# A change to a kernel

A Trainium2 kernel in raw Bass. Each change is traced through the code before it is run; then its result is given, and at the end why.

## The inputs

From the reference program:

~~~python
kernel_name = 'mk_decoder_preln_d4_seqx_r8_af9fd2'
~~~

The reference program's inputs, by name, type and shape:

~~~text
x: float32 [4, 256, 128]
ctx_768: float32 [4, 1601, 96]
mask_BxS_bf1: bool [4, 256]
mask_BxS2_bf1: bool [4, 1601]
L0_attn_Wq: float32 [128, 128]
L0_attn_Wk: float32 [128, 128]
L0_attn_Wv: float32 [128, 128]
L0_attn_Wo: float32 [128, 128]
L0_attn_ln_g: float32 [128]
L0_attn_ln_b: float32 [128]
L0_attn_head_scales: float32 [8]
L0_attn_head_dirs: float32 [8, 3]
L0_xattn_Wq: float32 [128, 1024]
L0_xattn_Wk: float32 [96, 1024]
L0_xattn_Wv: float32 [96, 1024]
L0_xattn_Wout: float32 [1024, 128]
L0_xattn_bout: float32 [128]
L0_ffn_w1: float32 [512, 128]
L0_ffn_b1: float32 [512]
L0_ffn_w2: float32 [128, 512]
L0_ffn_b2: float32 [128]
L1_attn_W_qkv: float32 [384, 128]
L1_attn_W_out: float32 [128, 128]
L1_xattn_Wq: float32 [128, 128]
L1_xattn_bq: float32 [128]
L1_xattn_Wk: float32 [96, 128]
L1_xattn_bk: float32 [128]
L1_xattn_Wv: float32 [96, 128]
L1_xattn_bv: float32 [128]
L1_xattn_Wo: float32 [128, 128]
L1_xattn_bo: float32 [128]
L1_ffn_gate_w: float32 [16, 128]
L1_ffn_w1: float32 [16, 128, 512]
L1_ffn_w2: float32 [16, 512, 128]
L2_attn_Wq1: float32 [128, 128]
L2_attn_Wq2: float32 [128, 128]
L2_attn_Wk1: float32 [128, 128]
L2_attn_Wk2: float32 [128, 128]
L2_attn_Wv: float32 [128, 256]
L2_attn_Wc: float32 [256, 128]
L2_attn_lq1: float32 [16, 8]
L2_attn_lk1: float32 [16, 8]
L2_attn_lq2: float32 [16, 8]
L2_attn_lk2: float32 [16, 8]
L2_xattn_Wq: float32 [128, 128]
L2_xattn_Wk: float32 [96, 128]
L2_xattn_Wv: float32 [96, 128]
L2_xattn_W_film_in: float32 [128, 256]
L2_xattn_b_film_in: float32 [256]
L2_xattn_W_film_out: float32 [128, 256]
L2_xattn_b_film_out: float32 [256]
L2_xattn_g_norm_in: float32 [128]
L2_xattn_b_norm_in: float32 [128]
L2_xattn_g_norm_out: float32 [128]
L2_xattn_b_norm_out: float32 [128]
L2_xattn_g_ffn: float32 [128]
L2_xattn_b_ffn: float32 [128]
L2_xattn_W1: float32 [128, 512]
L2_xattn_b1: float32 [512]
L2_xattn_W2: float32 [512, 128]
L2_xattn_b2: float32 [128]
L2_xattn_log_dt: float32 [128]
L2_xattn_A_re: float32 [128, 64]
L2_xattn_A_im: float32 [128, 64]
L2_xattn_C_re: float32 [128, 64]
L2_xattn_C_im: float32 [128, 64]
L2_xattn_D_skip: float32 [128]
L2_xattn_mod_gate: float32 []
L2_ffn_conv_w: float32 [128, 128, 3]
L2_ffn_conv_b: float32 [128]
L2_ffn_wqkv: float32 [384, 128]
L2_ffn_bqkv: float32 [384]
L2_ffn_wo: float32 [128, 128]
L2_ffn_bo: float32 [128]
L2_ffn_ln1_g: float32 [128]
L2_ffn_ln1_b: float32 [128]
L2_ffn_gate_w: float32 [128, 8]
L2_ffn_gate_b: float32 [8]
L2_ffn_w1: float32 [8, 128, 512]
L2_ffn_b1: float32 [8, 512]
L2_ffn_w2: float32 [8, 512, 128]
L2_ffn_b2: float32 [8, 128]
L2_ffn_ln2_g: float32 [128]
L2_ffn_ln2_b: float32 [128]
L3_attn_ln1_w: float32 [128]
L3_attn_ln1_b: float32 [128]
L3_attn_ln2_w: float32 [128]
L3_attn_ln2_b: float32 [128]
L3_attn_modr_w1: float32 [128, 32]
L3_attn_modr_b1: float32 [32]
L3_attn_modr_w2: float32 [32, 1]
L3_attn_modr_b2: float32 [1]
L3_attn_m_in_w: float32 [128, 512]
L3_attn_m_conv_w: float32 [256, 4]
L3_attn_m_conv_b: float32 [256]
L3_attn_m_xproj_w: float32 [256, 33]
L3_attn_m_out_w: float32 [256, 128]
L3_attn_moe_r_w: float32 [128, 8]
L3_attn_moe_r_b: float32 [8]
L3_attn_moe_w1: float32 [8, 128, 512]
L3_attn_moe_b1: float32 [8, 512]
L3_attn_moe_w2: float32 [8, 512, 128]
L3_attn_moe_b2: float32 [8, 128]
L3_xattn_W_d2v: float32 [128, 96]
L3_xattn_b_d2v: float32 [128]
L3_xattn_W_img: float32 [128, 128]
L3_xattn_b_img: float32 [128]
L3_xattn_W_txt: float32 [128, 128]
L3_xattn_b_txt: float32 [128]
L3_xattn_W_att0: float32 [64, 128]
L3_xattn_b_att0: float32 [64]
L3_xattn_W_att1: float32 [64, 128]
L3_xattn_b_att1: float32 [64]
L3_xattn_W_f1: float32 [512, 256]
L3_xattn_b_f1: float32 [512]
L3_xattn_W_f2: float32 [128, 512]
L3_xattn_b_f2: float32 [128]
L3_ffn_ln1_g: float32 [128]
L3_ffn_ln1_b: float32 [128]
L3_ffn_ln2_g: float32 [128]
L3_ffn_ln2_b: float32 [128]
L3_ffn_Wq: float32 [128, 128]
L3_ffn_bq: float32 [128]
L3_ffn_Wk: float32 [128, 128]
L3_ffn_bk: float32 [128]
L3_ffn_Wv: float32 [128, 128]
L3_ffn_bv: float32 [128]
L3_ffn_Wo: float32 [128, 128]
L3_ffn_bo: float32 [128]
L3_ffn_Wr: float32 [128, 8]
L3_ffn_br: float32 [8]
L3_ffn_e_w1: float32 [8, 128, 512]
L3_ffn_e_b1: float32 [8, 512]
L3_ffn_e_w2: float32 [8, 512, 128]
L3_ffn_e_b2: float32 [8, 128]
~~~

## The kernel

This version passes the check below. Parts that the changes do not touch are left out, as marked.

~~~python
from contextlib import ExitStack, contextmanager
import concourse.bass as bass
import numpy as np
from concourse import mybir
F32 = mybir.dt.float32
BF16 = mybir.dt.bfloat16
U8 = mybir.dt.uint8
I32 = mybir.dt.int32
ALU = mybir.AluOpType
ACT = mybir.ActivationFunctionType
X = mybir.AxisListType.X
RADD = bass.bass_isa.ReduceOp.add
RMAX = bass.bass_isa.ReduceOp.max
P = 128
B, S, C = 4, 256, 128
# ... lines 16 to 18 left out
CTX, CD = 1601, 96
JT = (CTX + P - 1) // P
JLAST = CTX - (JT - 1) * P
CHUNKS = [(c, min(512, CTX - c)) for c in range(0, CTX, 512)]
# ... lines 23 to 25 left out
class Core:
    def __init__(self, nc, ctx, dram):
        self.nc, self.ctx, self.dram = nc, ctx, dram
        self.turn = 0
        self.banks = [[ctx.enter_context(nc.semaphore(f"bank{b}_signal{i}")) for i in range(SIGNALS)]
# ... lines 31 to 34 left out
        self.zT = self.sb("z_columns", [P, N])
# ... lines 36 to 48 left out
        self.ps = ctx.enter_context(nc.psum_tensor("banks", [P, 8, 512], F32))
    def sb(self, name, shape, dt=F32, ctx=None):
        return (ctx or self.ctx).enter_context(self.nc.sbuf_tensor(name, shape, dt))
# ... lines 52 to 54 left out
        self.turn = 1 - self.turn
# ... lines 56 to 62 left out
    def loop(self, count):
        with self.nc.Fori(0, count) as i:
            turn = self.turn
# ... lines 66 to 71 left out
        self.engine, self.done, self.n = engine, done, 0
# ... lines 73 to 155 left out
def linear_columns(k, jobs):
    items = [(j, half) for j in jobs for half in range(2)]
    with k.stage() as (block, signal):
        product, by_act, by_dve = signal(), signal(), signal()
        def freed(eng, n):
            m = n - 8
            if m >= 0:
                eng.wait_ge(by_act if m % 2 else by_dve, m // 2 + 1)
# ... lines 164 to 172 left out
        def _(act):
            for n, ((dst, parts, bias, scale, func), half) in enumerate(items):
                if n % 2:
                    act.wait_ge(product, n + 1)
                    act.activation(dst[:, half * 512:(half + 1) * 512], k.ps[0:dst.shape[0], n % 8, :],
                                   func or ACT.Identity, bias=0.0 if bias is None else bias,
                                   scale=scale).then_inc(by_act, 1)
# ... lines 180 to 195 left out
def linear_rows(k, parts, write, width, row=None):
# ... lines 197 to 218 left out
def self_attention(k, ctx_name, qT, kT, v, y, heads, dv, causal=True):
# ... lines 220 to 228 left out
    with ExitStack() as ctx:
# ... lines 230 to 238 left out
        with k.stage() as (block, signal):
            scanned, reduced, turned, shifted, scored, exped, summed, copied, upright, recip, normed = (signal() for _ in range(11))
# ... lines 241 to 254 left out
            def _(pe):
# ... lines 256 to 272 left out
                def score(u):
                    pe.wait_ge(shifted, u + 1)
                    if u:
                        pe.wait_ge(copied, u)
# ... lines 277 to 290 left out
                    mm.then_inc(scored, 1)
                def turn(u):
                    pe.wait_ge(reduced, seen[u])
                    for s in range(len(units[u][2])):
                        mm = pe.transpose(k.ps[:, s, spare], low[:, u % 2, s, :], k.ident[:])
                    mm.then_inc(turned, 1)
# ... lines 297 to 314 left out
                pe.wait_ge(copied, len(units))
# ... lines 316 to 320 left out
            def _(act):
                for u, (b, g, segments) in enumerate(units):
                    act.wait_ge(scored, u + 1)
# ... lines 324 to 328 left out
                    act.copy(yT[:, first:first + n, g, :], k.ps[:, 4:4 + n, spare]).then_inc(copied, 1)
            @block.vector
            def _(dve):
                for u, (b, g, segments) in enumerate(units):
# ... lines 333 to 339 left out
                    if u >= 2:
                        dve.wait_ge(scored, u - 1)
# ... lines 342 to 346 left out
                for t in range(TILES):
# ... lines 348 to 351 left out
                    dve.tensor_tensor(y[:, t], o[:, :, 0:dv], rden[:, t, :, None].broadcast_to([P, heads, dv]), ALU.mult).then_inc(normed, 1)
# ... lines 353 to 369 left out
    return (pad_heads(np.tile(t, (1, 4)).astype(np.float32), d, 1).T for t in (cos, sin))
# ... lines 371 to 375 left out
WEIGHTS = {
    "L0_attn": [
        ("q", P, 2 * P, lambda i: pad_heads(i["L0_attn_Wq"].T, 16, 2)),
        ("q_turned", P, 2 * P, lambda i: pad_heads(turn_halves(i["L0_attn_Wq"].T, 16), 16, 2)),
        ("k", P, 2 * P, lambda i: pad_heads(i["L0_attn_Wk"].T, 16, 2)),
        ("k_turned", P, 2 * P, lambda i: pad_heads(turn_halves(i["L0_attn_Wk"].T, 16), 16, 2)),
        ("v", P, P, lambda i: i["L0_attn_Wv"].T),
        ("o", P, P, lambda i: i["L0_attn_Wo"].T),
# ... lines 384 to 389 left out
    "L2_attn": [
        ("q1", P, 4 * P, lambda i: pad_heads(i["L2_attn_Wq1"], 8, 4)),
# ... lines 392 to 402 left out
ORDER = ["L0_attn", "L0_xattn", "L0_ffn", "L1_attn", "L1_xattn", "L1_ffn",
         "L2_attn", "L2_xattn", "L2_ffn", "L3_attn", "L3_xattn", "L3_ffn"]
def places(table, size):
    at, out = 0, {}
# ... lines 407 to 410 left out
def load_weights(k, layer, ctx):
# ... lines 412 to 415 left out
    with k.stage() as (block, signal):
        here = signal()
        @block.sync
        def _(sp):
            if total:
                sp.dma_start(w[:], k.dram[layer + "_weights"]).then_inc(here, 16)
            if length:
                sp.dma_start(r[:], k.dram[layer + "_rows"].broadcast_to([P, length])).then_inc(here, 16)
            sp.wait_ge(here, 16 * (bool(total) + bool(length)))
    out = {n: w[0:e[1], at:at + e[2]] for n, (at, e) in where.items()}
    out.update({n: r[:, at:at + e[1]] for n, (at, e) in rows.items()})
    return out
def layer0_attention(k):
# ... lines 429 to 434 stand in the diff
        v = k.sb("L0_v", [P, TILES, H, 32], ctx=ctx)
        y = k.sb("L0_y", [P, TILES, H, d], ctx=ctx)
        geo = k.sb("L0_geo", [P, TILES, H, d], ctx=ctx)
        normalise(k, k.x, k.z)
        accumulate(k, k.z)
        normalise(k, k.z, k.z)
# ... lines 441 to 468 left out
def rotate(k, a, turned, w):
    G = a.shape[1]
    with k.stage() as (block, signal):
        own, sined = signal(), signal()
        views = [(g, slice(b * S, (b + 1) * S)) for g in range(G) for b in range(B)]
# ... lines 474 to 496 left out
def value_rows(k, parts, v, heads, d, row=None):
# ... lines 498 to 572 left out
def project_context(k, jobs_T, jobs_rows):
# ... lines 574 to 576 left out
    both = [("T", i) for i in items] + [("rows", r) for r in rows]
    with k.stage() as (block, signal):
        product, by_act, by_dve = signal(), signal(), signal()
        @block.tensor
        def _(pe):
            for n, (kind, item) in enumerate(both):
                if n >= 8:
                    pe.wait_ge(by_act if n % 2 else by_dve, (n - 8) // 2 + 1)
                if kind == "T":
# ... lines 586 to 591 left out
        def take(engine, n):
            kind, item = both[n]
            engine.wait_ge(product, n + 1)
            if kind == "T":
# ... lines 596 to 604 left out
            return write(engine.copy if n % 2 else engine.tensor_copy, j, src.shape[1], o)
        @block.scalar
        def _(act):
            for n in range(1, len(both), 2):
                take(act, n).then_inc(by_act, 1)
# ... lines 610 to 613 left out
WEIGHTS["L0_xattn"] = []
WEIGHTS["L1_xattn"] = [
    ("q", P, P, lambda i: i["L1_xattn_Wq"]),
    ("bq", P, 1, lambda i: col(i["L1_xattn_bq"])),
    ("k", CD, P, lambda i: i["L1_xattn_Wk"]),
    ("bk", P, 1, lambda i: col(i["L1_xattn_bk"])),
    ("v", CD, P, lambda i: i["L1_xattn_Wv"]),
    ("o", P, P, lambda i: i["L1_xattn_Wo"]),
]
ROWS["L0_xattn"] = [("bout", P, "L0_xattn_bout")]
ROWS["L1_xattn"] = [("bv", P, "L1_xattn_bv"), ("bo", P, "L1_xattn_bo")]
ALL = B * CTX
AT = (ALL + P - 1) // P
PARTS = (range(0, 24), range(24, AT))
HALVES = 2
BLOCKS = 8 * HALVES
UNITS = 2 * BLOCKS
# ... lines 631 to 639 stand in the diff
        @block.vector
        def _(dve):
            step = Steps(dve, own)
            for a, high, low in pairs:
                step(dve.tensor_copy(high, a))
                dve.tensor_tensor(low, a, high, ALU.subtract)
def height(j):
    return min(P, ALL - j * P)
def attend_all_places(k, c1, rows1, fold_q, fold_v, bufs):
    ring, top, folded_top, neg, low, spread_top, q1, first_sums, part, y, yT, gap, recip, zeros = bufs
    with k.stage() as (block, signal):
        scored, copied, shifted, exped, summed = (signal() for _ in range(5))
        maxed, half_fold, folded, turned, negated, spread, placed = (signal() for _ in range(7))
        queried, query_placed, lowest, differed, weighed = (signal() for _ in range(5))
# ... lines 654 to 681 stand in the diff
            def spread_out(u):
                pe.wait_ge(negated, u + 1)
                for a in range(4):
                    mm = pe.transpose(k.ps[:, 6, a * P:(a + 1) * P], neg[:, u % 4, a:a + 1].broadcast_to([P, P]), k.ident[:])
                mm.then_inc(spread, 1)
            def values(s):
                u, js = GROUP[s]
                bank = 4 + u % 2
                pe.wait_ge(exped, s + 1)
                if s == FIRST[u]:
                    if u >= 2:
                        pe.wait_ge(combined if u % 2 else evacuated, u // 2)
                    pe.matmul(k.ps[:, bank, 0:4 * CW], zeros[0:1, 0:P], zeros[0:1, 0:4 * CW], start=True, stop=False)
                for i, j in enumerate(js):
                    for a in range(4):
                        mm = pe.matmul(k.ps[:, bank, a * CW:(a + 1) * CW], ring[0:height(j), s % RING, i, a * P:(a + 1) * P],
                                       rows1[0:height(j), j, :], start=False, stop=s == LAST[u] and i == len(js) - 1 and a == 3)
# ... lines 699 to 705 stand in the diff
            def mix(n):
                pe.wait_ge(y_placed, n + 1)
                for a in range(4):
                    mm = pe.matmul(k.ps[:, 7, a * P:(a + 1) * P], yT[:, a * P:(a + 1) * P], fold_v[:, n // 2, :], start=True, stop=True)
                mm.then_inc(mixed, 1)
            query(0)
            for s in range(len(GROUP) + LAG + 3):
# ... lines 713 to 720 stand in the diff
                        mix(u // 2)
                if 0 <= s - LAG - 1 < len(GROUP):
# ... lines 723 to 729 stand in the diff
        def _(act):
            def place(u):
                act.wait_ge(spread, u + 1)
                if u >= 2:
# ... lines 734 to 743 stand in the diff
                full = [j for j in js if height(j) == P]
                ins = act.activation(ring[:, s % RING, 0:len(full), :], ring[:, s % RING, 0:len(full), :], ACT.Exp)
                if len(full) < len(js):
                    r = height(AT - 1)
                    ins = act.activation(ring[0:r, s % RING, len(full), :], ring[0:r, s % RING, len(full), :], ACT.Exp)
                ins.then_inc(exped, 1)
            def take(s):
                js = GROUP[s][1]
                for p in range(2):
                    act.wait_ge(scored, 2 * s + p + 1)
                    if s >= RING:
                        act.wait_ge(summed, s - RING + 1)
                    pair = js[2 * p:2 * p + 2]
                    r = height(pair[-1])
                    act.copy(ring[0:r, s % RING, 2 * p:2 * p + len(pair), :], k.ps[0:r, 2 * p:2 * p + len(pair), :]).then_inc(copied, 1)
            def weigh(n):
                act.wait_ge(differed, n + 1)
                act.activation(gap[:, n % 2], gap[:, n % 2], ACT.Exp).then_inc(weighed, 1)
            def place_rows(n):
                act.wait_ge(y_turned, n + 1)
                if n:
                    act.wait_ge(mixed, n)
                act.copy(yT[:], k.ps[0:CD, 7, :]).then_inc(y_placed, 1)
# ... lines 767 to 773 stand in the diff
                if 0 <= s - LAG < len(GROUP):
                    exponentials(s - LAG)
                if s < len(GROUP):
                    take(s)
# ... lines 778 to 784 stand in the diff
            step = Steps(dve, own)
            made = [0]
            behind = [0, 0]
            def shift(s):
                u, js = GROUP[s]
                dve.wait_ge(placed, u + 1)
                full = [j for j in js if height(j) == P]
                o = ring[:, s % RING, 0:len(full), :]
                ins = dve.tensor_tensor(o, o, spread_top[:, u % 2, None, :].broadcast_to([P, len(full), 512]), ALU.add)
                if len(full) < len(js):
                    r = height(AT - 1)
                    o = ring[0:r, s % RING, len(full), :]
                    ins = dve.tensor_tensor(o, o, spread_top[0:r, u % 2, :], ALU.add)
                ins.then_inc(shifted, 1)
            def maximum(s, p):
                u, js = GROUP[s]
                i = s - FIRST[u]
                pair = js[2 * p:2 * p + 2]
                r, m = height(pair[-1]), len(pair)
                dve.wait_ge(copied, 2 * s + p + 1)
# ... lines 805 to 807 left out
                before = ring[0:r, (s - 1) % RING, 2 * p:2 * p + m, :] if i == 1 else o
                if i > 1:
                    dve.wait_ge(maxed, behind[p])
                dve.tensor_tensor(o, before, ring[0:r, s % RING, 2 * p:2 * p + m, :], ALU.max).then_inc(maxed, 1)
# ... lines 812 to 818 left out
            def greatest(u):
                dve.wait_ge(turned, u + 1)
                dve.tensor_reduce(neg[:, u % 4, :], k.ps[:, 6, :].rearrange("p (a j) -> p a j", a=4), X, ALU.max,
                                  negate=True).then_inc(negated, 1)
# ... lines 823 to 828 left out
            def weight(n, part):
                return gap[:, n % 2, part, :, None].broadcast_to([P, 4, CW])
            def rows(bank):
                return k.ps[:, bank, 0:4 * CW].rearrange("p (a e) -> p a e", a=4)
            def evacuate(n):
                dve.wait_ge(summed, LAST[2 * n] + 1)
                dve.tensor_copy(first_sums[:], rows(4)).then_inc(evacuated, 1)
            def combine(n):
                dve.wait_ge(summed, LAST[2 * n + 1] + 1)
# ... lines 838 to 841 left out
                step.start(dve.tensor_tensor(part[:], first_sums[:], weight(n, 0), ALU.mult))
                step(dve.tensor_tensor(y[:], rows(5), weight(n, 1), ALU.mult))
                step(dve.tensor_tensor(y[:], y[:], part[:], ALU.add))
                step(dve.reciprocal(recip[:], y[:, :, CD]))
                dve.tensor_tensor(y[:, :, 0:CD], y[:, :, 0:CD], recip[:, :, None].broadcast_to([P, 4, CD]), ALU.mult).then_inc(combined, 1)
            def add(n):
                dve.wait_ge(mixed, n + 1)
                xs = k.x[:, 4 * (n % 2):4 * (n % 2) + 4, :].rearrange("p a c -> p (a c)")
                if n >= 2:
                    dve.wait_ge(added, n - 1)
# ... lines 852 to 857 stand in the diff
                        add(u // 2)
                if 0 <= s - LAG < len(GROUP):
                    shift(s - LAG)
# ... lines 861 to 881 stand in the diff
                pe.matmul(k.ps[:, h % 4, 0:CD], heads[:, h, 0, :], heads[:, h, 1, 0:CD], start=True, stop=True).then_inc(product, 1)
                if h >= 4:
                    pe.wait_ge(by_dve, h - 3)
                pe.matmul(k.ps[0:CD, 4 + h % 4, 0:P], heads[:, h, 2, 0:CD], heads[:, h, 3, :], start=True, stop=True).then_inc(product, 1)
        @block.scalar
# ... lines 887 to 893 stand in the diff
                dve.wait_ge(product, 2 * h + 2)
                dve.tensor_copy(fold_v[:, h, :], k.ps[0:CD, 4 + h % 4, 0:P]).then_inc(by_dve, 1)
# ... lines 896 to 925 stand in the diff
        to_columns(k, k.z, k.zT)
        with k.stage() as (block, signal):
# ... lines 928 to 937 stand in the diff
        def _(dve):
            for t in tiles:
                dve.memset(t[:], 0.0)
def split_rows(k, name, jobs, start=0, n=N, beside=None):
    items = [(w, src, bias, scale, parts, c, min(512, n - c)) for w, src, bias, scale, parts in jobs for c in range(0, n, 512)]
    with ExitStack() as ctx:
        whole = k.sb(name + "_whole", [P, 2, 512], ctx=ctx)
        rest = k.sb(name + "_rest", [P, 2, 512], ctx=ctx)
        with k.stage() as (block, signal):
# ... lines 947 to 950 left out
            def _(pe):
                for n, (w, src, _, _, _, c, m) in enumerate(items):
# ... lines 953 to 956 left out
            def _(act):
                def rounded(n):
                    _, _, _, _, parts, c, m = items[n]
                    act.wait_ge(rested, n + 1)
                    act.copy(parts[:, 1, c:c + m], rest[:, n % 2, 0:m]).then_inc(middle, 1)
                for n, (w, src, bias, scale, parts, c, m) in enumerate(items):
# ... lines 963 to 967 left out
                    act.copy(parts[:, 0, c:c + m], whole[:, n % 2, 0:m]).then_inc(high, 1)
# ... lines 969 to 972 left out
            def _(dve):
# ... lines 974 to 977 left out
                for n, (w, src, bias, scale, parts, c, m) in enumerate(items):
# ... lines 979 to 985 left out
def spread_queries(k, parts, queries):
    d = 8
    with k.stage() as (block, signal):
        there, placed = signal(), signal()
        @block.sync
        def _(sp):
# ... lines 992 to 995 left out
            for c, (part, _) in enumerate(PART_PAIRS):
                for r in range(2):
                    at = 16 * c + 8 * r
                    sp.dma_start(own[at:at + d, r], rows[r, part]).then_inc(placed, 16)
            sp.wait_ge(placed, 32 * len(PART_PAIRS))
PART_PAIRS = [(0, 0), (0, 1), (1, 0), (1, 1), (0, 2), (2, 0)]
def clipped_attention(k, b, keys, parts, queries, pick, v, y, nans, bufs):
    H, d, K, LAST = 16, 8, 96, 99
    probs, mx, cols, nm, floor, rden, marks, limit, sums = bufs
# ... lines 1005 to 1007 left out
    here = bass.ds(b * S, S)
    with k.stage() as (block, signal):
        arrived = [signal() for _ in range(H // 2)]
        scanned, reduced, own, shifted, turned, placed, spread, floored = (signal() for _ in range(8))
        scored, exped, clipped, summed, kept = (signal() for _ in range(5))
        upright, normed = signal(), signal()
        @block.sync
        def _(sp):
            for p in range(H // 2):
                for c, (_, part) in enumerate(PART_PAIRS):
                    sp.dma_start(keys[16 * c:16 * c + 16, p, :], parts[16 * p:16 * p + 16, part, :]).then_inc(arrived[p], 16)
# ... lines 1019 to 1021 left out
        def _(pe):
            def scan(h, i):
                if i >= 2:
                    pe.wait_ge(reduced, SCANS * h + i - 1)
                elif h:
                    pe.wait_ge(floored if i else placed, h)
# ... lines 1028 to 1031 left out
            def turn(h):
                pe.wait_ge(shifted, h + 1)
                for it in range(TPB):
                    mm = pe.matmul(k.ps[0:LAST, 4, it * P:(it + 1) * P], cols[:, it, :], k.identb[:], start=True, stop=True)
                mm.then_inc(turned, 1)
            def spread_out(h):
                pe.wait_ge(placed, h + 1)
                pe.matmul(k.ps[:, 5, 0:S], pick[:], queries[:, h, here], start=True, stop=True).then_inc(spread, 1)
            def score(h, g):
# ... lines 1041 to 1047 left out
                mm.then_inc(scored, 1)
# ... lines 1049 to 1088 left out
        def _(act):
# ... lines 1090 to 1095 left out
            for h in range(H):
                for g, js in enumerate(GROUPS1):
                    n = len(GROUPS1) * h + g
                    act.wait_ge(scored, n + 1)
# ... lines 1100 to 1108 left out
        def _(dve):
# ... lines 1110 to 1125 left out
            def place(h):
                dve.wait_ge(turned, h + 1)
                dve.tensor_copy(queries[K:LAST, h, here], k.ps[K:LAST, 4, 0:S]).then_inc(placed, 1)
            def clip(h, g):
# ... lines 1130 to 1133 left out
                js = GROUPS1[g]
# ... lines 1135 to 1169 left out
def layer1_context(k):
    H, d = 16, 8
    LAST = 99
    with ExitStack() as ctx:
# ... lines 1174 to 1194 left out
        bufs = (k.sb("L1x_probs", [P, 2, 4, S], ctx=ctx), k.sb("L1x_maxima", [P, 8], ctx=ctx), cols,
# ... lines 1196 to 1198 left out
        with k.stage() as (block, signal):
            here, own, rows = signal(), signal(), signal()
            @block.sync
            def _(sp):
                sp.dma_start(c_all[:], k.dram["context"].rearrange("b c n -> c b n")).then_inc(here, 16)
                sp.wait_ge(here, 16)
            @block.vector
            def _(dve):
                step = Steps(dve, own)
                dve.tensor_reduce(three[:], k.ident[:, 96:LAST], X, ALU.add).then_inc(rows, 1)
# ... lines 1209 to 1214 left out
                dve.wait_ge(here, 16)
# ... lines 1216 to 1381 left out
def layer1_attention(k):
    H, d, G = 16, 8, 4
    with ExitStack() as ctx:
# ... lines 1385 to 1424 left out
        with k.loop(B) as b:
# ... lines 1426 to 1434 left out
            with k.stage() as (block, signal):
                scored, taken, summed, own, normed = (signal() for _ in range(5))
                @block.tensor
                def _(pe):
                    def score(u):
                        if u >= 2:
                            pe.wait_ge(taken, u - 1)
                        for i in range(2):
                            h = 2 * u + i
                            bank = 2 * (u % 2) + i
                            pe.matmul(k.ps[:, bank, 0:S], kb[:, h // 4, h % 4, 0:P], qb[:, h // 4, :], start=True, stop=True)
                            mm = pe.matmul(k.ps[:, bank, S:S + P], kb[:, h // 4, h % 4, P:S], qb[:, h // 4, P:S], start=True, stop=True)
                        mm.then_inc(scored, 1)
# ... lines 1448 to 1464 left out
                def _(dve):
# ... lines 1466 to 1476 left out
                    for u in range(pairs):
                        dve.wait_ge(scored, u + 1)
# ... lines 1479 to 1503 left out
def experts(k, name, E, xT, gates, acc, b1, func):
    with ExitStack() as ctx:
# ... lines 1506 to 1508 left out
        def load(block, here, slot, e):
            @block.sync
            def _(sp):
                sp.dma_start(w[:, slot].rearrange("p a f d -> p (a f d)"), source[bass.ds(e, 1), :, :].rearrange("o p n -> (o p) n")).then_inc(here, 16)
                sp.wait_ge(here, 16)
# ... lines 1514 to 1827 left out
        before = k.sb("L3a_before", [P, TPB, S], ctx=ctx)
        strict = k.sb("L3a_strictly_before", [P, P], ctx=ctx)
        rank, chosen, at, weight = (k.sb("L3a_" + n, [P, TILES], ctx=ctx) for n in ("rank", "chosen", "position", "weight"))
# ... lines 1831 to 1833 left out
        sp = k.sb("L3a_sp", [P, TILES, 33], ctx=ctx)
# ... lines 1835 to 2009 left out
def best_places(k, w, ct, c_all, hidden):
    H = 4
    with ExitStack() as ctx:
# ... lines 2013 to 2030 left out
        with k.loop(B) as b:
# ... lines 2032 to 2043 left out
            with k.stage() as (block, signal):
                scored, copied, topped, exped, left, weighed, taken, recip, turned, moved, summed, stored = (signal() for _ in range(12))
                @block.tensor
                def _(pe):
# ... lines 2048 to 2070 left out
                    for u, (it, h) in enumerate(units):
                        if u:
                            pe.wait_ge(copied, u)
# ... lines 2074 to 2076 left out
                        mm.then_inc(scored, 1)
# ... lines 2078 to 2081 left out
                def _(act):
                    def copy(u):
                        act.wait_ge(scored, u + 1)
                        if u >= 2:
                            act.wait_ge(topped, u - 1)
                            act.wait_ge(exped, u - 1)
                        act.copy(sc[:, u % 2, :], k.ps[:, 0:4, :].rearrange("p a n -> p (a n)")[:, 0:CTX]).then_inc(copied, 1)
                    def move(it):
                        for i in range(4):
# ... lines 2091 to 2095 left out
                            act.copy(pT[0:r, i % 2, 0:c], k.ps[0:r, 4 + i % 2, 0:c]).then_inc(moved, 1)
# ... lines 2097 to 2132 left out
                def _(dve):
# ... lines 2134 to 2142 left out
                    for u in range(len(units)):
                        dve.wait_ge(copied, u + 1)
# ... lines 2145 to 2190 left out
def filter_spectrum(k, w, spectrum, c_all, seen, hidden):
    full = [P, P, LOW]
    with ExitStack() as ctx:
# ... lines 2194 to 2200 left out
        with k.stage() as (block, signal):
            here, masks, powers, own = (signal() for _ in range(4))
            sines, sined, exps, exped = (signal() for _ in range(4))
            @block.sync
            def _(sp):
                sp.dma_start(tables[:], k.dram["L2s_tables"]).then_inc(here, 16)
                sp.dma_start(seen[:], k.dram["context_mask"]).then_inc(masks, 16)
                sp.dma_start(c_all[:], k.dram["context"].rearrange("b c n -> c b n")).then_inc(here, 16)
                sp.wait_ge(here, 32)
# ... lines 2210 to 2290 left out
        with k.stage() as (block, signal):
            product, copied, spectral = signal(), signal(), signal()
            @block.tensor
            def _(pe):
# ... lines 2295 to 2298 left out
                pe.wait_ge(copied, 4)
# ... lines 2300 to 2306 left out
            def _(dve):
                for i in range(4):
                    dve.wait_ge(product, i + 1)
                    dve.tensor_copy(kt[:, 32 * i:32 * i + 32, :].rearrange("p d a -> p (d a)"), k.ps[0:LOW, i, :]).then_inc(copied, 1)
# ... lines 2311 to 2313 left out
def layer2_context(k):
    with ExitStack() as ctx:
# ... lines 2316 to 2326 left out
        with k.stage() as (block, signal):
            here = signal()
            @block.sync
            def _(sp):
                sp.dma_start(mask[:], k.dram["text_mask"]).then_inc(here, 16)
                sp.wait_ge(here, 16)
            @block.vector
            def _(dve):
                dve.wait_ge(here, 16)
# ... lines 2336 to 2466 left out
def scaled_columns(k, weight, src, dst, scale, bias):
    n = src.shape[1]
    chunks = [(c, min(512, n - c)) for c in range(0, n, 512)]
    with k.stage() as (block, signal):
        product, by_act, by_dve = signal(), signal(), signal()
        @block.tensor
        def _(pe):
            for i, (c, m) in enumerate(chunks):
                if i >= 8:
                    pe.wait_ge(by_act if i % 2 else by_dve, (i - 8) // 2 + 1)
                pe.matmul(k.ps[:, i % 8, 0:m], weight, src[:, c:c + m], start=True, stop=True).then_inc(product, 1)
        @block.scalar
        def _(act):
            for i, (c, m) in enumerate(chunks):
                if i % 2:
                    act.wait_ge(product, i + 1)
                    act.activation(dst[:, c:c + m], k.ps[:, i % 8, 0:m], ACT.Identity, bias=bias, scale=scale).then_inc(by_act, 1)
# ... lines 2484 to 2489 left out
def attend_image(k, b, q1, k1, v1, fused, bufs):
    d = 64
    probs, mx, shift, sums, rden, tmp = bufs
    groups = [range(j, min(j + 4, JT)) for j in range(0, JT, 4)]
    scans = [(it, c, n) for it in range(TPB) for c, n in CHUNKS]
    with k.stage() as (block, signal):
        scanned, reduced, own, shifted, turned, placed = (signal() for _ in range(6))
        scored, exped, summed, kept, upright = (signal() for _ in range(5))
        @block.tensor
        def _(pe):
            def score(g):
# ... lines 2501 to 2506 left out
                mm.then_inc(scored, 1)
# ... lines 2508 to 2513 left out
            for n, (it, c, m) in enumerate(scans):
                if n >= 2:
                    pe.wait_ge(reduced, n - 1)
                pe.matmul(k.ps[:, 4 + n % 2, 0:m], q1[:, it * P:(it + 1) * P], k1[:, c:c + m], start=True, stop=True).then_inc(scanned, 1)
# ... lines 2518 to 2521 left out
            pe.wait_ge(placed, 1)
# ... lines 2523 to 2531 left out
        def _(act):
            act.wait_ge(turned, 1)
            act.copy(q1[d:d + 1, :], k.ps[d:d + 1, 7, 0:S]).then_inc(placed, 1)
            for g, js in enumerate(groups):
                act.wait_ge(scored, g + 1)
# ... lines 2537 to 2542 left out
            act.copy(sums[:], k.ps[0:d + 1, 6, 0:S]).then_inc(kept, 1)
# ... lines 2544 to 2558 left out
def layer3_context(k):
    with ExitStack() as ctx:
# ... lines 2561 to 2569 left out
        with ExitStack() as inner:
            big = k.sb("L3x_big", [P, B * CTX], ctx=inner)
            ints = k.sb("L3x_integers", [P, B * CTX], BF16, ctx=inner)
            with ExitStack() as first:
                vis = k.sb("L3x_visual", [P, B * CTX], ctx=first)
                with k.stage() as (block, signal):
                    here = signal()
                    @block.sync
                    def _(sp):
                        sp.dma_start(big[0:CD, :].rearrange("c (b n) -> c b n", b=B), k.dram["context"].rearrange("b c n -> c b n")).then_inc(here, 16)
                        sp.wait_ge(here, 16)
# ... lines 2581 to 2599 left out
            q1 = k.sb("L3x_q_batch", [P, S], ctx=inner)
            k1 = k.sb("L3x_k", [P, CTX], ctx=inner)
            v1 = k.sb("L3x_v", [P, JT, 65], ctx=inner)
            bufs = (k.sb("L3x_probs", [P, 2, 4, S], ctx=inner), k.sb("L3x_maxima", [P, 2 * len(CHUNKS)], ctx=inner),
# ... lines 2604 to 2624 left out
            for i in range(2):
                to_columns(k, fused, k.zT)
                with k.loop(B) as b:
                    with k.stage() as (block, signal):
                        product, taken, seen, copied = (signal() for _ in range(4))
                        both = joint[:, 2 + i:3 + i]
                        @block.tensor
                        def _(pe):
                            pe.matmul(k.ps[:, 0, 0:S], halves[:], k.zT[:, bass.ds(b * S, S)], start=True, stop=True).then_inc(product, 1)
                            pe.wait_ge(copied, 1)
# ... lines 2635 to 2643 left out
                        def _(act):
                            act.wait_ge(product, 1)
                            act.mul(q1[:], k.ps[:, 0, 0:S], P ** -0.5)
                            for n, (c, m) in enumerate(CHUNKS):
# ... lines 2648 to 2651 left out
                        def _(dve):
                            dve.tensor_copy(qb[:], ints[:, bass.ds(b * CTX, CTX)]).then_inc(copied, 1)
# ... lines 2654 to 2659 left out
                    attend_image(k, b, q1, k1, v1, fused, bufs)
        with ExitStack() as inner:
# ... lines 2662 to 2684 left out
BUILD = {
    "L0_attn": layer0_attention, "L0_xattn": layer0_context, "L1_xattn": layer1_context,
    "L0_ffn": layer0_ffn, "L1_attn": layer1_attention, "L1_ffn": layer1_ffn,
    "L2_attn": layer2_attention, "L2_ffn": layer2_ffn, "L3_attn": layer3_attention, "L3_ffn": layer3_ffn,
    "L2_xattn": layer2_context, "L3_xattn": layer3_context,
}
def streamed(inputs):
    heads = np.zeros((8, P, 4, P), np.float32)
    wq, wk, wv = (inputs[n].reshape(-1, 8, P) for n in ("L0_xattn_Wq", "L0_xattn_Wk", "L0_xattn_Wv"))
    heads[:, :, 0] = wq.transpose(1, 2, 0)
# ... lines 2695 to 2706 stand in the diff
            "L3a_experts": expert_blocks(inputs["L3_attn_moe_w1"], inputs["L3_attn_moe_w2"]),
            "L3f_experts": expert_blocks(inputs["L3_ffn_e_w1"], inputs["L3_ffn_e_w2"])}
def dram_inputs(inputs):
    arrays = {"x": inputs["x"].reshape(TILES, P, C).transpose(1, 0, 2)}
    for layer in ORDER:
        table = WEIGHTS.get(layer)
        if table:
            _, total = places(table, 2)
            block = np.zeros((P, total), np.float32)
            at = 0
            for name, rows, columns, lay in table:
                block[0:rows, at:at + columns] = lay(inputs)
                at += columns
            arrays[layer + "_weights"] = block
        if layer in ROWS:
            arrays[layer + "_rows"] = np.concatenate([inputs[i].reshape(1, -1) for _, _, i in ROWS[layer]], 1)
    arrays.update(streamed(inputs))
    return {n: np.ascontiguousarray(a) for n, a in arrays.items()}
def build_program(nc, dram, out, layers):
    with ExitStack() as ctx:
        k = Core(nc, ctx, dram)
        make_constants(k)
        mark_rows(k)
        with k.stage() as (block, signal):
            here = signal()
            @block.sync
            def _(sp):
# ... lines 2734 to 2741 stand in the diff
            stored = signal()
            @block.sync
            def _(sp):
                sp.dma_start(out, k.x[:]).then_inc(stored, 16)
                sp.wait_ge(stored, 16)
def kernel(**inputs):
    import concourse.bacc as bacc
    from concourse.bass_utils import run_bass_kernel_spmd
    arrays = dram_inputs({n: np.asarray(a) for n, a in inputs.items()})
    nc = bacc.Bacc("TRN2", target_bir_lowering=False, num_devices=1)
    dram = {n: nc.dram_tensor("in_" + n, a.shape, mybir.dt.from_np(a.dtype), kind="ExternalInput").ap()
            for n, a in arrays.items()}
    out = nc.dram_tensor("out_x", (P, TILES, C), F32, kind="ExternalOutput").ap()
    build_program(nc, dram, out, ORDER)
    result = run_bass_kernel_spmd(nc, [{"in_" + n: a for n, a in arrays.items()}], core_ids=[0]).results[0]["out_x"]
    return np.ascontiguousarray(result.transpose(1, 0, 2)).reshape(B, S, C)
~~~

## The check

Each version is built for the chip and then run in the instruction-level simulator with its race detector on. The run must end, and the outputs must be finite and agree with the reference within bounds. A version can fail by a data race, a semaphore race, a deadlock, NaN or inf, wrong values, a read of memory that it has not written, or a refusal by the build. The simulator fills memory that was never written with NaN and refuses most reads of bytes that still belong to an earlier tile. The race detector takes semaphore waits and drains, with what follows from them, as order. Queue order serves between TensorE's matmuls and transposes, except in the row-tile case below; on another engine it does not order a compute instruction's write after an earlier compute instruction's read, whatever the distance. It also counts as data races, when nothing orders them, two engines on one PSUM bank and 32-partition quadrant, reads included; two matmuls from different row tiles of one tiling mode into one bank and quadrant; and two Pool instructions in which different Q7 cores both read or both write the same 16 partitions, the cores being counted from each operand's start partition. A wait on an engine's compute instruction covers its earlier compute instructions. Most reads of SBUF or PSUM bytes last written under another tensor's name are refused, padding included.

## Change 1, to the kernel above

~~~diff
--- before.py
+++ after.py
@@ -429,6 +429,8 @@
     H, d, G = 8, 16, 2
     with ExitStack() as ctx:
         w = load_weights(k, "L0_attn", ctx)
+        if k.context_ahead:
+            k.context_ahead.begin(k)
         raw = [k.sb(f"L0_raw{i}", [P, G, N], ctx=ctx) for i in range(4)]
         q, qt, kk, kt = raw
         direct = [k.sb(f"L0_direct{i}", [P, G, N], ctx=ctx) for i in range(2)]
@@ -631,9 +633,11 @@
 GROUP = [(u, PARTS[u % 2][c:c + 4]) for u in range(UNITS) for c in range(0, len(PARTS[u % 2]), 4)]
 FIRST = [min(s for s, g in enumerate(GROUP) if g[0] == u) for u in range(UNITS)]
 LAST = [max(s for s, g in enumerate(GROUP) if g[0] == u) for u in range(UNITS)]
-LAG = 8
-RING = 10
+LAG = 9
+RING = 11
 CW = CD + 1
+QUERY_AFTER = [sum(LAST[u] + 3 < FIRST[2 * n - 2] + 5 for u in range(UNITS)) for n in range(BLOCKS)]
+TURN_AFTER = [1 + sum(FIRST[2 * n] + 5 <= LAST[u] + 1 for n in range(BLOCKS - 1)) for u in range(UNITS)]
 def split_in_two(k, pairs):
     with k.stage() as (block, signal):
         own = signal()
@@ -654,28 +658,39 @@
         evacuated, own, combined, y_turned, y_placed, mixed, added = (signal() for _ in range(7))
         @block.tensor
         def _(pe):
+            def thrice(n, part):
+                return fold_q[:, n // 2, part, :]
             def query(n):
                 if n >= 3:
                     pe.wait_ge(added, n - 2)
                 if n:
-                    pe.wait_ge(query_placed, n)
-                pe.matmul(k.ps[0:CD, 7, :], fold_q[:, n // 2, :], k.zT[:, (n % 2) * 512:(n % 2 + 1) * 512],
+                    pe.wait_ge(query_placed, 3 * n)
+                if n > 1:
+                    pe.wait_ge(placed, QUERY_AFTER[n])
+                for part, bank in enumerate((7, 6)):
+                    pe.matmul(k.ps[:, bank, :], thrice(n, part), k.zT[:, (n % 2) * 512:(n % 2 + 1) * 512],
+                              start=True, stop=True).then_inc(queried, 1)
+                pe.wait_ge(query_placed, 3 * n + 1)
+                pe.matmul(k.ps[:, 7, :], thrice(n, 2), k.zT[:, (n % 2) * 512:(n % 2 + 1) * 512],
                           start=True, stop=True).then_inc(queried, 1)
             def score(s):
                 u, js = GROUP[s]
                 if s == FIRST[u] and u % 2 == 0:
-                    pe.wait_ge(query_placed, u // 2 + 1)
-                for p in range(2):
-                    if s:
-                        pe.wait_ge(copied, 2 * s - 1 + p)
-                    for i, j in enumerate(js[2 * p:2 * p + 2]):
-                        mm = pe.matmul(k.ps[0:height(j), 2 * p + i, :], c1[:, j * P:j * P + height(j)], q1[:, u // 2 % 2, :],
-                                       start=True, stop=True)
-                    mm.then_inc(scored, 1)
+                    pe.wait_ge(query_placed, 3 * (u // 2 + 1))
+                if s:
+                    pe.wait_ge(copied, 2 * s)
+                for part in range(3):
+                    for i, j in enumerate(js):
+                        r = slice(32 * i, 32 * i + 32)
+                        mm = pe.matmul(k.ps[0:height(j), i, :], c1[r, j // 4, part, 0:height(j)], q1[r, u // 2 % 2, part, :],
+                                       start=part == 0, stop=part == 2)
+                        if part == 2 and (i == 1 or i == len(js) - 1):
+                            mm.then_inc(scored, 1)
             def turn(u):
                 pe.wait_ge(folded, u + 1)
                 if u:
                     pe.wait_ge(placed, u)
+                pe.wait_ge(query_placed, 3 * TURN_AFTER[u])
                 for a in range(4):
                     mm = pe.transpose(k.ps[:, 6, a * P:(a + 1) * P], folded_top[:, a * P:(a + 1) * P], k.ident[:])
                 mm.then_inc(turned, 1)
@@ -699,7 +714,7 @@
                 mm.then_inc(summed, 1)
             def turn_rows(n):
                 pe.wait_ge(combined, n + 1)
-                pe.wait_ge(query_placed, min(n + 3, BLOCKS))
+                pe.wait_ge(query_placed, 3 * min(n + 3, BLOCKS))
                 for a in range(4):
                     mm = pe.transpose(k.ps[0:CD, 7, a * P:(a + 1) * P], y[:, a, 0:CD], k.ident[:])
                 mm.then_inc(y_turned, 1)
@@ -713,8 +728,8 @@
                 if s < len(GROUP):
                     score(s)
                 for u in range(UNITS):
-                    if s == LAST[u] + 1:
-                        turn(u)
+                    if s == LAST[u] + 2:
+                        spread_out(u)
                     if s == FIRST[u] + 5 and u % 2 == 0 and u + 2 < UNITS:
                         query(u // 2 + 1)
                     if s == LAST[u] + LAG + 3 and u % 2:
@@ -723,7 +738,7 @@
                     values(s - LAG - 1)
                 for u in range(UNITS):
                     if s == LAST[u] + 1:
-                        spread_out(u)
+                        turn(u)
                     if s == LAST[u] + LAG + 2 and u % 2:
                         turn_rows(u // 2)
         @block.scalar
@@ -734,10 +749,11 @@
                     act.wait_ge(shifted, LAST[u - 2] + 1)
                 act.copy(spread_top[:, u % 2, :], k.ps[:, 6, :]).then_inc(placed, 1)
             def query(n):
-                act.wait_ge(queried, n + 1)
                 if n >= 2:
                     act.wait_ge(scored, 2 * LAST[2 * n - 3] + 2)
-                act.copy(q1[:, n % 2, :], k.ps[0:CD, 7, :]).then_inc(query_placed, 1)
+                for part, bank in enumerate((7, 6, 7)):
+                    act.wait_ge(queried, 3 * n + part + 1)
+                    act.copy(q1[:, n % 2, part, :], k.ps[:, bank, :]).then_inc(query_placed, 1)
             def exponentials(s):
                 js = GROUP[s][1]
                 act.wait_ge(shifted, s + 1)
@@ -767,7 +783,7 @@
             query(0)
             for s in range(len(GROUP) + LAG + 3):
                 for u in range(UNITS):
-                    if s == LAST[u] + 2:
+                    if s == LAST[u] + 3:
                         place(u)
                     if s == LAST[u] + LAG + 3 and u % 2:
                         place_rows(u // 2)
@@ -778,7 +794,7 @@
                 for u in range(UNITS):
                     if s == FIRST[u] + 5 and u % 2 == 0 and u + 2 < UNITS:
                         query(u // 2 + 1)
-                    if s == LAST[u] + 3 and u % 2:
+                    if s == LAST[u] + 4 and u % 2:
                         weigh(u // 2)
         @block.vector
         def _(dve):
@@ -852,6 +868,8 @@
                 dve.tensor_tensor(xs, xs, k.ps[:, 7, :], ALU.add).then_inc(added, 1)
             for s in range(len(GROUP) + LAG + 3):
                 for u in range(UNITS):
+                    if s == LAST[u] + 2:
+                        greatest(u)
                     if s == LAST[u] + LAG + 2:
                         (combine if u % 2 else evacuate)(u // 2)
                     if s == LAST[u] + LAG + 4 and u % 2:
@@ -861,21 +879,21 @@
                 if s < len(GROUP):
                     maximum(s, 0)
                 for u in range(UNITS):
-                    if s == LAST[u] + 1:
-                        greatest(u)
-                    if s == LAST[u] + 2 and u % 2:
+                    if s == LAST[u] + 3 and u % 2:
                         differ(u // 2)
                 if s < len(GROUP):
                     maximum(s, 1)
                     if s == LAST[GROUP[s][0]]:
                         fold(GROUP[s][0])
             add(BLOCKS - 1)
-def fold_weights(k, heads, fold_q, fold_v):
+def fold_weights(k, a):
     H = 8
+    heads, fold_q, fold_v = a.heads, a.fold_q, a.fold_v
     with k.stage() as (block, signal):
         product, by_act, by_dve = signal(), signal(), signal()
         @block.tensor
         def _(pe):
+            pe.wait_ge(a.here, 48)
             for h in range(H):
                 if h >= 4:
                     pe.wait_ge(by_act, h - 3)
@@ -887,7 +905,9 @@
         def _(act):
             for h in range(H):
                 act.wait_ge(product, 2 * h + 1)
-                act.mul(fold_q[:, h, :], k.ps[:, h % 4, 0:CD], 1.5 * P ** -0.5).then_inc(by_act, 1)
+                act.mul(fold_q[:, h].rearrange("p t (r d) -> p t r d", r=4),
+                        k.ps[:, h % 4, 0:CD].rearrange("p (t d) -> p t d", t=3)[:, :, None, :].broadcast_to([P, 3, 4, 32]),
+                        1.5 * P ** -0.5).then_inc(by_act, 1)
         @block.vector
         def _(dve):
             for h in range(H):
@@ -896,30 +916,38 @@
 class ContextAhead:
     def __init__(self, k, ctx):
         self.here = ctx.enter_context(k.nc.semaphore("context_loaded"))
-        self.c1 = k.sb("L0x_context", [CD, ALL], ctx=ctx)
+        self.c1 = k.sb("L0x_context", [P, (AT + 3) // 4, 3, P], ctx=ctx)
         self.rows1 = k.sb("L0x_context_rows", [P, AT, CW], ctx=ctx)
-        self.heads = k.sb("L0x_all_weights", [P, 8, 4, P], ctx=ctx)
+        self.fold_q = k.sb("L0x_folded_q", [P, 8, 3, P], ctx=ctx)
+        self.fold_v = k.sb("L0x_folded_v", [CD, 8, P], ctx=ctx)
+        self.unfolded = ExitStack()
+        self.heads = k.sb("L0x_all_weights", [P, 8, 4, P], ctx=self.unfolded)
         with k.stage() as (block, signal):
             @block.gpsimd
             def _(pool):
                 pool.memset(self.rows1[:], 1.0)
+        self.begun = False
+    def begin(self, k):
+        self.begun = True
         with k.stage() as (block, signal):
             @block.sync
             def _(sp):
                 sp.dma_start(self.heads[:], k.dram["L0x_heads"]).then_inc(self.here, 16)
-                sp.dma_start(self.c1[:].rearrange("c (b n) -> c b n", b=B), k.dram["context"].rearrange("b c n -> c b n")).then_inc(self.here, 16)
+                sp.dma_start(self.c1[:].rearrange("p g t j -> p (g t j)"), k.dram["context_thirds"]).then_inc(self.here, 16)
                 sp.dma_start(self.rows1[:, :, 0:CD], k.dram["context_rows"]).then_inc(self.here, 16)
 def layer0_context(k):
     with k.ahead, ExitStack() as ctx:
+        a = k.context_ahead
+        if not a.begun:
+            a.begin(k)
+        with a.unfolded:
+            fold_weights(k, a)
         w = load_weights(k, "L0_xattn", ctx)
-        a = k.context_ahead
-        fold_q = k.sb("L0x_folded_q", [P, 8, CD], ctx=ctx)
-        fold_v = k.sb("L0x_folded_v", [CD, 8, P], ctx=ctx)
         zeros = k.sb("L0x_zeros", [P, 512], BF16, ctx=ctx)
         bufs = (k.sb("L0x_ring", [P, RING, 4, 512], ctx=ctx), k.sb("L0x_maxima", [P, 2, 2, 512], ctx=ctx),
                 k.sb("L0x_folded_maxima", [P, 512], ctx=ctx), k.sb("L0x_minus_max", [P, 4, 4], ctx=ctx),
                 k.sb("L0x_lowest", [P, 4], ctx=ctx), k.sb("L0x_spread", [P, 2, 512], ctx=ctx),
-                k.sb("L0x_q_context", [CD, 2, 512], ctx=ctx), k.sb("L0x_first_sums", [P, 4, CW], ctx=ctx),
+                k.sb("L0x_q_context", [P, 2, 3, 512], ctx=ctx), k.sb("L0x_first_sums", [P, 4, CW], ctx=ctx),
                 k.sb("L0x_weighted", [P, 4, CW], ctx=ctx), k.sb("L0x_y", [P, 4, CW], ctx=ctx), k.sb("L0x_y_columns", [CD, 512], ctx=ctx),
                 k.sb("L0x_gap", [P, 2, 2, 4], ctx=ctx), k.sb("L0x_reciprocal", [P, 4], ctx=ctx), zeros)
         normalise(k, k.x, k.z)
@@ -928,10 +956,8 @@
             @block.vector
             def _(dve):
                 dve.memset(zeros[:], 0.0)
-                dve.wait_ge(a.here, 48)
                 dve.tensor_tensor(k.x[:], k.x[:], w["bout"][:, None, :].broadcast_to([P, TILES, P]), ALU.add)
-        fold_weights(k, a.heads, fold_q, fold_v)
-        attend_all_places(k, a.c1, a.rows1, fold_q, fold_v, bufs)
+        attend_all_places(k, a.c1, a.rows1, a.fold_q, a.fold_v, bufs)
 def clear(k, *tiles):
     with k.stage() as (block, signal):
         @block.vector
@@ -2695,12 +2721,16 @@
     heads[:, :, 1, :CD] = wk.transpose(1, 2, 0)
     heads[:, :, 2, :CD] = wv.transpose(1, 2, 0)
     heads[:, :, 3] = inputs["L0_xattn_Wout"].reshape(8, P, P)
+    columns = inputs["ctx_768"].reshape(ALL, CD).T
+    thirds = np.zeros((4, 32, (AT + 3) // 4, 3, P), np.float32)
+    for j in range(AT):
+        thirds[j % 4, :, j // 4, :, 0:height(j)] = columns[:, j * P:j * P + height(j)].reshape(3, 32, -1).transpose(1, 0, 2)
     rows = np.zeros((AT * P, CD), np.float32)
     rows[:ALL] = inputs["ctx_768"].reshape(ALL, CD)
     tables = np.concatenate([by_low_time(0), by_low_time(1)], 1)
     return {"L2s_tables": tables, "context_mask": inputs["mask_BxS2_bf1"].view(np.uint8).reshape(1, B * CTX),
             "text_mask": inputs["mask_BxS_bf1"].view(np.uint8).reshape(TILES, P).T,
-            "context": inputs["ctx_768"].transpose(0, 2, 1), "L0x_heads": heads.transpose(1, 0, 2, 3),
+            "context": inputs["ctx_768"].transpose(0, 2, 1), "context_thirds": thirds.reshape(P, -1), "L0x_heads": heads.transpose(1, 0, 2, 3),
             "context_rows": rows.reshape(AT, P, CD).transpose(1, 0, 2),
             "L1f_experts": expert_blocks(inputs["L1_ffn_w1"], inputs["L1_ffn_w2"]),
             "L2f_experts": expert_blocks(inputs["L2_ffn_w1"], inputs["L2_ffn_w2"]),
@@ -2734,8 +2764,7 @@
                 sp.dma_start(k.x[:], dram["x"]).then_inc(here, 16)
                 sp.wait_ge(here, 16)
         k.ahead = ExitStack()
-        if "L0_xattn" in layers:
-            k.context_ahead = ContextAhead(k, k.ahead)
+        k.context_ahead = ContextAhead(k, k.ahead) if "L0_xattn" in layers else None
         for layer in layers:
             BUILD[layer](k)
         with k.stage() as (block, signal):
~~~

### Trace

**Step 1. Hunks in order.**
- `layer0_attention`: calls `k.context_ahead.begin(k)` after its weights load.
- Constants: LAG 8→9, RING 10→11; new `QUERY_AFTER`, `TURN_AFTER`.
- PE `query`: three products on banks 7, 6, 7, with waits on `placed` and `query_placed`. `score`: three K=32 parts per place, row tile i into bank i. `turn`: waits `query_placed`.
- `turn_rows`: count times 3.
- PE loop: `spread_out` moves to LAST+2 and `turn` goes after `values`.
- ACT: `query` makes three copies; `place` moves to LAST+3 and `weigh` to LAST+4.
- DVE: `greatest` moves to LAST+2 and `differ` to LAST+3.
- `fold_weights`: PE waits `here` 48; `fold_q` is written fourfold.
- `ContextAhead`: c1 becomes [128,13,3,128]; fold_q and fold_v move in; heads sits on its own stack; the DMAs move to `begin`.
- `layer0_context`: folds first, frees heads, and q1 becomes [128,2,3,512].
- Host: `context_thirds`. `build_program`: `context_ahead` may be None.

**Step 2. Constants.** ALL = 6404, so AT = 51, and height(50) = 4. PARTS have 24 and 27 places, so 6 and 7 groups. FIRST[2n] = 13n, LAST[2n] = 13n+5, FIRST[2n+1] = 13n+6, LAST[2n+1] = 13n+12. Every group starts at a multiple of 4, so j%4 = i. The short group is 48, 49, 50.

**Step 3. Layout.** `thirds[j % 4, :, j // 4, :, 0:height(j)]` has shape (32,3,h). The right side is (3,32,h) transposed to (32,3,h). Row 32i+d, part t therefore holds context column 32t+d of place j. `fold_q[:, h]` viewed as p t r d receives PSUM column 32t+d for every r, so q1 row 32r+d, part t holds query component 32t+d. The three parts sum all 96 components. Both c1 and its DRAM source are 128 × 4992. The ACT operands have three free dims, [3,4,32], with a zero step only on the source.

**Step 4. Score on the array.** Do different row tiles meet in one bank? Output `k.ps[0:height(j), i, :]` pairs row tile 32i with bank i, in all three parts and for every s. Banks 4 to 7 get no score writes. Start partitions 0/32/64/96 are the legal tile rows. `start=part == 0` clears only bank i, and each bank has a single group, so no group loses its bits. For j=50, four columns at c1 rows 64:96 go to bank 2, partitions 0:4, and ACT copies r=4.

**Step 5. `scored` count.** Four places increment at i=1 and i=3; three places increment at i=1 and i=2. That is two per group, as `take` expects with 2s+p+1. The increment at i=1 must also cover i=0 from another row tile. The Trainium skill's TensorE page has matmuls finishing in program order, with a single increment on the last tile sound, and the check lets a wait cover earlier instructions. While ACT reads banks 0 and 1, part 2 may still write banks 2 and 3, which are different banks. Rewriting waits `copied` 2s, meaning both copies of s-1.

**Step 6. Bank 6, query against spread.** query(n), n≥1, runs at s = 13(n-1)+5. For n=2, s=18: LAST+3 < 18 holds for LAST 5 and 12, giving QUERY_AFTER 2. In general it is 2n-2, so unit 2n-3 has been placed. Its spread was issued at 13(n-1)+1, and the next turn comes at 13(n-1)+6. For n=1 only query 0 has used the bank, and `query_placed` 3 covers it. FIRST[-2] at n=0 is a legal Python index and is unused because of `if n > 1`.
turn(0) at s=6: TURN_AFTER = 1+1 = 2, so it waits 6, queries 0 and 1. turn(1), s=13: 2. turn(2), s=19: 18 ≤ 19 gives 3. turn(31): 16, wait 48, and exactly 16 queries exist. Ordered throughout.

**Step 7. Bank 7.** Part 2 waits `query_placed` 3n+1, the copy of part 0. query(n) waits 3n and, from n=3, `added` n-2. turn_rows(m) runs at 13m+23 and mix(m) at 13m+24. query(m+2) runs at 13m+18 and query(m+3) at 13m+31. `3 * min(n + 3, BLOCKS)` names exactly queries 0..m+2. For m=15 it is 48. No overlap remains.

**Step 8. q1 slots.** ACT overwrites slot n%2 after `scored` 2·LAST[2n-3]+2, the final part-2 matmul of block n-2. PE reads after 3(u//2+1). The first read at s=0 waits 3, and query(0) runs before both loops.

**Step 9. Cycles?** In query(n), PE issues parts 0 and 1 and waits for ACT's first copy. ACT reaches it after take(s), whose score(s) PE has already issued. ACT's `scored` wait for n=2 concerns s=12, long issued at 18. PE's `placed` 2n-2 was fed by ACT three iterations earlier (s=15). `added` for n=3 at s=31 comes from DVE at s=25.
Unit 1: fold at 12, turn at PE 13, greatest at the top of DVE 14, spread at PE 14 after score(14), place at the top of ACT 15. shift(6) needs `placed` 2 at DVE 15, and exponentials(6) follow place on ACT 15. The odd unit is the tight one and it still closes. Unit 0: place at ACT 8, shift(0) at DVE 9.

**Step 10. Ring.** take(11) waits `summed` 1, from values(0) at PE iteration 10, which waits exponentials(0) at ACT 9. At s=215, values(204) belongs to iteration 214. The slack is the old one. place(u) waits shifted LAST[u-2]+1, issued by DVE at LAST[u-2]+9, against place at LAST[u-2]+16.

**Step 11. neg, folded_top, gap.** greatest(u) moves one iteration but still precedes fold(u+1), at least six iterations after LAST[u]. differ moves with it, after greatest and before combine at LAST+11; weigh at LAST+4 follows differ at LAST+3. The bodies of fold and differ are left out, but the order of accesses around them is kept. Unit 31's last items end at len+LAG+2, inside the loop, with add(15) after it.

**Step 12. Loading.** rows1 is memset in its own stage before `begin`. Three DMAs raise `here` to 48 and PE waits the whole count before its first heads read. DVE and ACT in the fold read only PSUM, after `product`. c1 and rows1 are read in later stages. The removed DVE wait guarded none of its own operands: bout has the load's own wait.
Heads is last on the ahead stack and L0_attn's tensors are gone by then, so freeing is last in, first out. Its successors, ring and q1, are written by ACT before any read, each over the range later read. fold_q and fold_v are written whole for 8 heads.

**Step 13. Space.** Context phase: c1 shrinks 25616→19968, fold_q grows 9216, ring 8192, q1 8192, and heads' 16384 goes: net about +3.6 KB, on a printed sum near 181 KB plus x, z, zT and constants (about 13 KB or more), against about 212,800. In L0_attn, growth is 10736 B; printed buffers there give about 143 KB plus the core. Its inner buffers are left out, so the total cannot be formed, though a margin of tens of KB is visible.

**Step 14. Weighing.** No fault was found. The riskiest new access is query's write to bank 6 between place and turn, closed by `pe.wait_ge(placed, QUERY_AFTER[n])` and `pe.wait_ge(query_placed, 3 * TURN_AFTER[u])`. Remaining doubts are the ordering of row tiles behind one increment and the unseen space in L0_attn. The forecast is a pass.

Verdict before the run: it passes the check (chance of passing: 85 in 100).

### Result

The version passed the check. It also gave the right result on a Trainium2 chip.

## Why change 1 passed

A near version failed with a data race:

~~~text
PsumBankConflict: PSUM bank conflict (core 0): PE WRITE(banks) and the earlier PE WRITE(banks) both use PSUM bank 0, partitions 0-31, and nothing orders them: the earlier instruction is PE instruction #852 and engine PE is only synchronized with PE instructions through #851. PSUM collision: two Tensor Engine matmuls from different row tiles (stationary operands at SBUF partitions 0 and 32, tiling mode 32x128) write the same PSUM bank quadrant (partitions 0-127 and 0-127) without ordering. The PE array runs different row tiles of one tiling mode concurrently; on trn2 this is NRT error 1004 (PSUM_COLLISION) at 4 or more fp32 columns per matmul and silently wrong sums at 1-2 columns.
[cut]
~~~

From that version to this one (the hunks that bear on the fault; 2 others are left out):

~~~diff
--- before.py
+++ after.py
@@ -682,6 +682,6 @@
                 for part in range(3):
                     for i, j in enumerate(js):
-                        r = 32 * ((i + part) % 4)
-                        mm = pe.matmul(k.ps[0:height(j), i, :], c1[r:r + 32, j * P:j * P + height(j)], q1[r:r + 32, u // 2 % 2, part, :],
+                        r = slice(32 * i, 32 * i + 32)
+                        mm = pe.matmul(k.ps[0:height(j), i, :], c1[r, j // 4, part, 0:height(j)], q1[r, u // 2 % 2, part, :],
                                        start=part == 0, stop=part == 2)
                         if part == 2 and (i == 1 or i == len(js) - 1):
@@ -917,5 +917,5 @@
     def __init__(self, k, ctx):
         self.here = ctx.enter_context(k.nc.semaphore("context_loaded"))
-        self.c1 = k.sb("L0x_context", [P, ALL], ctx=ctx)
+        self.c1 = k.sb("L0x_context", [P, (AT + 3) // 4, 3, P], ctx=ctx)
         self.rows1 = k.sb("L0x_context_rows", [P, AT, CW], ctx=ctx)
         self.fold_q = k.sb("L0x_folded_q", [P, 8, 3, P], ctx=ctx)
@@ -2723,9 +2723,7 @@
     heads[:, :, 3] = inputs["L0_xattn_Wout"].reshape(8, P, P)
     columns = inputs["ctx_768"].reshape(ALL, CD).T
-    thirds = np.zeros((4, 32, ALL), np.float32)
-    for i in range(4):
-        for part in range(3):
-            for j in range(i, AT, 4):
-                thirds[(i + part) % 4, :, j * P:j * P + height(j)] = columns[32 * part:32 * part + 32, j * P:j * P + height(j)]
+    thirds = np.zeros((4, 32, (AT + 3) // 4, 3, P), np.float32)
+    for j in range(AT):
+        thirds[j % 4, :, j // 4, :, 0:height(j)] = columns[:, j * P:j * P + height(j)].reshape(3, 32, -1).transpose(1, 0, 2)
     rows = np.zeros((AT * P, CD), np.float32)
     rows[:ALL] = inputs["ctx_768"].reshape(ALL, CD)
~~~

The riskiest place is `score`, which adds three K=32 matmuls per place into one bank. Here `r = slice(32 * i, 32 * i + 32)` depends only on `i`, and so does the bank in `k.ps[0:height(j), i, :]`. Bank 0 is therefore always written from the row tile at partition 0, bank 1 from 32, bank 2 from 64 and bank 3 from 96, in all three parts. Queue order then suffices within each bank. The three thirds can share one row tile because `thirds[j % 4, :, j // 4, :, ...]` stacks them along the free dimension, and every group starts at a multiple of 4, so `j % 4` equals `i`.

The near version used `r = 32 * ((i + part) % 4)`. For i=0, part 0 reads rows from 0 and part 1 reads rows from 32, both into bank 0. The message names that bank and exactly those partitions, 0 and 32, in tiling mode 32x128.

The deciding rule stands in the check and the message: matmuls from different row tiles of one tiling mode may not write one bank and quadrant without ordering. The Trainium skill's PSUM page agrees, reporting error 1004 at 4 or more columns; these matmuls have 512.

The trace in hindsight. The forecast was right. Step 4 decided it by asking whether different row tiles meet in one bank and tying tile 32i to bank i.

Step 10 is false in "At s=215, values(204)": GROUP has 208 entries, so the last `take` is 207. It waits `summed` 197, from values(196) at iteration 206.

Step 12's "Its successors, ring and q1" is a guess about the allocator, since `w` and `zeros` are made before the ring. Its "Heads is last on the ahead stack" is also false as written: heads is allocated last but is held by its own `self.unfolded`, as Step 1 says, and that is why it can be freed while `k.ahead` stays open. Step 11 rested on the left-out bodies of `fold` and `differ`.

The pass settles, for the simulator, the doubts about one increment behind two row tiles and about the unseen space in L0_attn. The run on the chip gave the right result as well.

To carry over. When a contraction is split into row-tiled matmuls that accumulate in PSUM, list the operand start partition for each bank over all the parts. Every unordered matmul write of one tiling mode to one bank and quadrant must come from the same row tile.
